# A change to a kernel

A Trainium2 kernel in Tile. Each change is traced through the code before it is run; then its result is given, and at the end why.

## The inputs

From the reference program:

~~~python
kernel_name = 'mk_xattn_seq_d4_seqx_r4_974c2d'
~~~

The reference program's inputs, by name, type and shape:

~~~text
x: float32 [4, 1024, 256]
ctx_1024: float32 [4, 77, 256]
mask_1x1xSxS_bk0: bool [1, 1, 1024, 1024]
L0_xattn_sa_wq: float32 [256, 256]
L0_xattn_sa_bq: float32 [256]
L0_xattn_sa_wk: float32 [256, 256]
L0_xattn_sa_bk: float32 [256]
L0_xattn_sa_wv: float32 [256, 256]
L0_xattn_sa_bv: float32 [256]
L0_xattn_sa_wo: float32 [256, 256]
L0_xattn_sa_bo: float32 [256]
L0_xattn_ca_wq: float32 [256, 256]
L0_xattn_ca_bq: float32 [256]
L0_xattn_ca_wk: float32 [256, 256]
L0_xattn_ca_bk: float32 [256]
L0_xattn_ca_wv: float32 [256, 256]
L0_xattn_ca_bv: float32 [256]
L0_xattn_ca_wo: float32 [256, 256]
L0_xattn_ca_bo: float32 [256]
L0_xattn_ff_w1: float32 [256, 1024]
L0_xattn_ff_b1: float32 [1024]
L0_xattn_ff_w2: float32 [1024, 256]
L0_xattn_ff_b2: float32 [256]
L0_xattn_ln1_g: float32 [256]
L0_xattn_ln1_b: float32 [256]
L0_xattn_ln2_g: float32 [256]
L0_xattn_ln2_b: float32 [256]
L0_xattn_ln3_g: float32 [256]
L0_xattn_ln3_b: float32 [256]
L1_xattn_Wq: float32 [3, 256, 256]
L1_xattn_bq: float32 [3, 256]
L1_xattn_Wk: float32 [3, 256, 256]
L1_xattn_bk: float32 [3, 256]
L1_xattn_Wv: float32 [3, 256, 256]
L1_xattn_bv: float32 [3, 256]
L1_xattn_gamma: float32 [3, 256]
L1_xattn_beta: float32 [3, 256]
L1_xattn_Wff: float32 [3, 256, 256]
L1_xattn_bff: float32 [3, 256]
L2_xattn_Wq: float32 [256, 256]
L2_xattn_bq: float32 [256]
L2_xattn_Wk: float32 [256, 256]
L2_xattn_bk: float32 [256]
L2_xattn_Wv: float32 [256, 256]
L2_xattn_bv: float32 [256]
L2_xattn_Wo: float32 [256, 256]
L2_xattn_bo: float32 [256]
L2_xattn_gamma: float32 [256]
L2_xattn_beta: float32 [256]
L3_xattn_Wq: float32 [256, 256]
L3_xattn_bq: float32 [256]
L3_xattn_Wk: float32 [256, 256]
L3_xattn_bk: float32 [256]
L3_xattn_Wv: float32 [256, 256]
L3_xattn_bv: float32 [256]
L3_xattn_ln_gamma: float32 [256]
L3_xattn_ln_beta: float32 [256]
~~~

## The kernel

This version passes the check below. Parts that the changes do not touch are left out, as marked.

~~~python
from contextlib import ExitStack
import concourse.bass as bass
import concourse.tile as tile
from concourse import mybir
from concourse._compat import with_exitstack
from concourse.bass import ts
from concourse.masks import make_identity
F32 = mybir.dt.float32
BF16 = mybir.dt.bfloat16
U8 = mybir.dt.uint8
AF = mybir.ActivationFunctionType
ALU = mybir.AluOpType
AX = mybir.AxisListType
PSUM = bass.MemoryType.PSUM
P = 128
NB, S, C, SC = 4, 1024, 256, 77
NT = S // P
NC = C // P
G = 4
MASKED = -1.0e30
FLOOR = -1.0e29
NEG = -4294967296.0
LAST = (NT - 2, NT - 1)
class Heads:
    def __init__(self, dh, slot, ka, kb, vw):
        self.dh, self.slot, self.ka, self.kb, self.vw = dh, slot, ka, kb, vw
        self.J = P // slot
        self.n = G * self.J
        self.vs = dh + 1
        self.vcols = self.n * self.vs + vw - self.vs
        self.orows = P if self.J > 1 else vw
H16 = Heads(dh=16, slot=32, ka=16, kb=17, vw=32)
H4 = Heads(dh=64, slot=128, ka=97, kb=97, vw=65)
ATT = ["sa", "ca", "l1_0", "l1_1", "l1_2", "l2", "l3"]
COL_ATT = {n: 8 * i for i, n in enumerate(ATT)}
COL_LN = 8 * len(ATT)
COL_B1 = COL_LN + 12
NCOLS = COL_B1 + 8
ROW = {n: i for i, n in enumerate(ATT)}
NORM = {"l1_0": 0, "l1_1": 1, "l1_2": 2, "l2": 3, "l3": 4}
def run_all(*gens):
    gens = list(gens)
    while gens:
# ... lines 44 to 49 stand in the diff
        self.flip = 0
    def evac(self, out, src, scale=None, bias=None):
        nc = self.nc
        self.flip ^= 1
        if self.flip:
            if scale is None:
                nc.vector.tensor_copy(out, src)
            else:
                nc.vector.tensor_scalar(out, src, scale, bias, ALU.mult, ALU.add)
        elif scale is None:
            nc.scalar.copy(out, src)
        else:
            nc.scalar.activation(out, src, AF.Identity, bias=bias, scale=scale)
    def to_channels(self, dst, src, c, scale=None, bias=None):
        nc = self.nc
        for cc in range(NC):
            pt = self.p1.tile([P, 512], F32, tag="p1", name="pt")
            for i in range(4):
                nc.tensor.transpose(pt[:, ts(i, P)], src[:, i, ts(cc, P)], self.ident)
            self.evac(
                dst[:, cc, ts(c, 512)],
                pt,
                None if scale is None else scale[:, cc : cc + 1],
                None if bias is None else bias[:, cc : cc + 1],
            )
    def moments(self, b):
        nc, x = self.nc, self.x[b]
        mv = self.small.tile([P, NT, 2], F32, tag="mv", name="mv")
        for t in range(NT):
            st = self.small.tile([P, nc.vector.BN_STATS_DIM], F32, tag="st", name="st")
            nc.vector.bn_stats(st, x[:, t, :])
            nc.vector.bn_aggr(mv[:, t, :], st)
        return mv
    def power(self, v, half):
        out = self.small.tile([P, NT], F32, tag="pw", name="pw")
        self.nc.gpsimd.tensor_tensor(out, v, half, ALU.pow)
        return out
    def rsqrt_var(self, mv, eps):
        v = self.small.tile([P, NT], F32, tag="va", name="va")
        self.nc.vector.tensor_scalar(v, mv[:, :, 1], eps, None, ALU.add)
        return self.power(v, self.minus_half)
    def norm_to_channels(self, b, k):
        nc, x = self.nc, self.x[b]
        mv = self.moments(b)
        rstd = self.rsqrt_var(mv, 1e-5)
        hT = self.work.tile([P, NC, S], F32, tag="hT", name="hT", bufs=2)
        for c in range(2):
            xn = self.work.tile([P, 4, C], F32, tag="xn", name="xn", bufs=1)
            for i in range(4):
                t = 4 * c + i
                nc.vector.tensor_scalar(
                    xn[:, i, :], x[:, t, :], mv[:, t, 0:1], rstd[:, t : t + 1], ALU.subtract, ALU.mult
                )
            at = COL_LN + 4 * (k - 1)
            self.to_channels(hT, xn, c, self.cols[:, at : at + 2], self.cols[:, at + 2 : at + 4])
        return hT
    def norm_in_place(self, b, mv, rstd, gb):
        nc, x = self.nc, self.x[b]
        for t in range(NT):
            tmp = self.late.tile([P, C], F32, tag="tmp", name="tmp", bufs=3)
            nc.vector.scalar_tensor_tensor(
                tmp, x[:, t, :], mv[:, t, 0:1], gb[:, 0:C], ALU.subtract, ALU.mult
            )
            nc.vector.scalar_tensor_tensor(
                x[:, t, :], tmp, rstd[:, t : t + 1], gb[:, C : 2 * C], ALU.mult, ALU.add
            )
    def x_to_channels(self, b):
        xT = self.work.tile([P, NC, S], F32, tag="hT", name="hT", bufs=2)
# ... lines 118 to 120 left out
    def project_heads(self, outs, src, w, col, func):
        nc = self.nc
        n = src.shape[-1]
        for g in range(G):
            for c in range(0, n, 512):
                m = min(512, n - c)
                pp = self.p1.tile([P, 512], F32, tag="p1", name="pp")
# ... lines 128 to 135 left out
        for cc in range(NC):
            nc.tensor.matmul(out, srcT[:, cc, tok : tok + n], w[:, cc, :], start=cc == 0, stop=False)
        nc.tensor.matmul(out, self.ones_row[0:1, 0:n], row, start=False, stop=True)
    def new_v(self, pool, h, rows, kt, tag, bufs):
        nc = self.nc
        v = pool.tile([rows, kt, h.vcols], F32, tag=tag, name=tag, bufs=bufs)
        heads = v[:, :, 0 : h.n * h.vs].rearrange("p k (h d) -> p k h d", d=h.vs)
        nc.gpsimd.memset(heads[:, :, :, h.dh : h.vs], 1.0)
        if h.vw > h.vs:
            nc.gpsimd.memset(v[:, :, h.n * h.vs : h.vcols], 0.0)
        return v, heads
    def load_attention(self, name, has_wo):
        nc, t = self.nc, self.t
        got = {}
        kinds = [("wq", 512), ("wk", 512), ("wv", C)] + ([("wo", C)] if has_wo else [])
        for kind, width in kinds:
            w = self.wpool.tile([P, NC, width], F32, tag=kind, name=kind, bufs=2)
            nc.sync.dma_start(out=w, in_=t[f"{name}_{kind}"].rearrange("(cc p) o -> p cc o", p=P))
            got[kind] = w
        rows = self.wpool.tile([1, 2 * C], F32, tag="rows", name="rows", bufs=2)
        nc.sync.dma_start(out=rows, in_=t["rows"][ROW[name] : ROW[name] + 1, :])
        got["bv"], got["bo"] = rows[:, 0:C], rows[:, C : 2 * C]
        if name in NORM:
            gb = self.late.tile([P, 2 * C], F32, tag="gb", name="gb", bufs=2)
            nc.gpsimd.dma_start(out=gb, in_=t["norms"][NORM[name], :].partition_broadcast(P))
            got["gb"] = gb
        got["cq"], got["ck"] = COL_ATT[name], COL_ATT[name] + 4
        return got
    def query(self, w, hT, func):
        qt = [self.work.tile([P, S], F32, tag="QT", name="QT", bufs=G) for _ in range(G)]
        self.project_heads(qt, hT, w["wq"], w["cq"], func)
        return qt
    def keys_values(self, h, w, hT, func):
        nc = self.nc
        kt = [self.work.tile([P, S], F32, tag="KT", name="KT", bufs=G) for _ in range(G)]
        self.project_heads(kt, hT, w["wk"], w["ck"], func)
        v, heads = self.new_v(self.work, h, P, NT, "V", 2)
        for t in range(0, NT, 2):
            pv = self.p1.tile([P, 2, C], F32, tag="p1", name="pv")
            for i in range(2):
                self.tokens_times(pv[:, i, :], hT, (t + i) * P, w["wv"], w["bv"])
            nc.scalar.activation(
                heads[:, t : t + 2, :, 0 : h.dh], pv.rearrange("p k (h d) -> p k h d", d=h.dh), func
            )
        return kt, v
    def context_keys_values(self, h, w, func):
        nc = self.nc
        kt = [self.cross.tile([P, NB * SC], F32, tag="KTc", name="KTc", bufs=G) for _ in range(G)]
        self.project_heads(kt, self.ctxT, w["wk"], w["ck"], func)
        v, heads = self.new_v(self.cross, h, SC, NB, "Vc", 2)
        for b in range(0, NB, 2):
            pv = self.p1.tile([P, 2, C], F32, tag="p1", name="pv")
            for i in range(2):
                self.tokens_times(pv[:SC, i, :], self.ctxT, (b + i) * SC, w["wv"], w["bv"])
            nc.scalar.activation(
                heads[:, b : b + 2, :, 0 : h.dh], pv[:SC].rearrange("p k (h d) -> p k h d", d=h.dh), func
            )
        return kt, v
# ... lines 194 to 200 stand in the diff
            for cc in range(NC):
                nc.tensor.matmul(ps[:, :m], self.ones, srcT[:, cc, c : c + m], start=cc == 0, stop=cc == NC - 1)
            nc.vector.tensor_scalar(m01[:, c : c + m], ps[:, :m], 0.0, None, ALU.not_equal)
        for g in range(G):
            nc.gpsimd.tensor_tensor(kt[g][0:64, :], kt[g][0:64, :], m01[0:64, :n], ALU.mult)
            nc.vector.tensor_scalar(kt[g][96:97, :], m01[96:97, :n], 1.0, -8.0 * NEG, ALU.subtract, ALU.mult)
    def query_mask(self, b):
        nc = self.nc
        s = self.small.tile([P, NT], F32, tag="qs", name="qs")
        nc.vector.tensor_reduce(s, self.x[b], AX.X, ALU.add)
        qm = self.small.tile([P, NT], F32, tag="qm", name="qm")
        nc.vector.tensor_scalar(qm, s, 0.0, None, ALU.not_equal)
        return qm
    def new_shift(self):
        mp = self.work.tile([P, NT, P], F32, tag="mp", name="mp", bufs=2)
        self.nc.gpsimd.memset(mp, 0.0)
        return mp
    def shift_columns(self, h, mp):
        return mp.rearrange("p t (j s) -> p t j s", s=h.slot)[:, :, :, h.dh]
    def shift(self, mp, qt):
        nc = self.nc
        for c in range(2):
            pt = self.p1.tile([P, 512], F32, tag="p1", name="pm")
            for i in range(4):
                nc.tensor.transpose(pt[:, ts(i, P)], mp[:, 4 * c + i, :], self.ident)
            nc.vector.tensor_tensor(qt[:, ts(c, 512)], qt[:, ts(c, 512)], pt, ALU.add)
    def self_maxima(self, h, qt, kt, mask):
        nc = self.nc
        mx = self.small.tile([P, NT, h.J, 2], F32, tag="mx", name="mx", bufs=2)
        for t in range(NT):
            for i, (k, j) in enumerate((k, j) for k in range(2) for j in range(h.J)):
                rows = slice(j * h.slot, j * h.slot + h.ka)
                pa = self.p1.tile([P, 512], F32, tag="p1", name="pa")
                nc.tensor.matmul(pa, qt[rows, ts(t, P)], kt[rows, ts(k, 512)], start=True, stop=True)
                out = mx[:, t, j, k : k + 1]
                if mask is None:
                    nc.vector.tensor_reduce(out, pa, AX.X, ALU.max)
                else:
                    nc.vector.tensor_tensor_reduce(
                        out=pa, in0=pa, in1=mask[:, t, ts(k, 512)], scale=1.0, scalar=FLOOR,
                        op0=ALU.add, op1=ALU.max, accum_out=out,
                    )
                if i % 2:
                    yield
        mp = self.new_shift()
        nc.vector.tensor_reduce(self.shift_columns(h, mp), mx, AX.X, ALU.max, negate=True)
        self.shift(mp, qt)
    def cross_maxima(self, h, qt, kt, b):
        nc = self.nc
        mx = self.small.tile([P, NT, h.J, G], F32, tag="mxc", name="mxc", bufs=2)
        for t in range(NT):
            for j in range(h.J):
                rows = slice(j * h.slot, j * h.slot + h.ka)
                pa = self.p1.tile([P, G, P], F32, tag="p1", name="pa")
# ... lines 255 to 263 left out
    def weigh(self, h, g, qt, kt, v, v_tile, nk, kw, scale, att, mask=None, qm=None):
        nc = self.nc
        for c in range(2):
            po = self.p1.tile([P, 512], F32, tag="p1", name="po")
            for units in self.pairs(h, nk):
                pb = self.pb.tile([P, 2, 512], F32, tag="pb", name="pb")
# ... lines 270 to 272 left out
                for u, (j, k) in enumerate(units):
                    rows = slice(j * h.slot, j * h.slot + h.kb)
# ... lines 275 to 277 left out
                pt = self.work.tile([P, 2, 512], F32, tag="PT", name="PT", bufs=2)
                n = len(units)
                nc.scalar.activation(pt[:kw, :n, :], pb[:kw, :n, :], AF.Exp, scale=scale)
                for u, (j, k) in enumerate(units):
                    at = (g * h.J + j) * h.vs
# ... lines 283 to 287 left out
            ot = self.work.tile([P, 512], F32, tag="OT", name="OT", bufs=2)
            nc.vector.tensor_copy(ot[: h.orows, :], po[: h.orows, :])
            pt = self.p1.tile([P, 4, P], F32, tag="p1", name="pt")
# ... lines 291 to 313 left out
        return self.work.tile([P, NT, C], F32, tag="att", name="att", bufs=1)
    def self_attention(self, h, qt, kt, v, scale, mask_a=None, mask_b=None, qm=None):
        att = self.new_att()
        run_all(self.self_maxima(h, qt[0], kt[0], mask_a))
        for g in range(G):
            gens = [self.weigh(h, g, qt[g], kt[g], v, lambda k: k, NT, P, scale, att, mask_b, qm)]
            if g + 1 < G:
                gens.append(self.self_maxima(h, qt[g + 1], kt[g + 1], mask_a))
            run_all(*gens)
        return att
    def cross_attention(self, h, b, qt, kt, v, scale, qm=None):
        att = self.new_att()
        self.cross_maxima(h, qt, kt, b)
        for g in range(G):
            run_all(self.weigh(h, g, qt[g], kt[g][:, ts(b, SC)], v, lambda k: b, 1, SC, scale, att, None, qm))
        return att
    def add_projected(self, b, att, w):
        nc, x = self.nc, self.x[b]
        aT = self.work.tile([P, NC, S], F32, tag="hT", name="hT", bufs=2)
# ... lines 333 to 335 left out
            pp = self.p1.tile([P, 2, C], F32, tag="p1", name="pp")
# ... lines 337 to 345 left out
        ready = prepare(0)
# ... lines 347 to 353 left out
        late = NT - len(LAST)
        with self.tc.tile_pool(name="kind", bufs=1) as pool:
            ones = pool.tile([P, P], BF16, tag="onesb", name="onesb")
            nc.vector.tensor_copy(ones, self.ones)
            sums = [self.p1.tile([P, 512], F32, tag="p1", name="ps") for _ in range(2)]
# ... lines 359 to 376 left out
            kind = self.small.tile([1, 1], mybir.dt.int32, tag="kind", name="kind", bufs=1)
# ... lines 378 to 383 left out
        kind = self.mask_kind()
# ... lines 385 to 392 left out
            with tc.tile_pool(name="work_f", bufs=1) as self.work:
# ... lines 394 to 397 left out
        with self.tc.tile_pool(name="masks", bufs=1) as pool:
# ... lines 399 to 410 left out
            def attend(b, ready):
                return self.self_attention(H16, *ready, 0.25, *masks)
            self.staged(prepare, attend, lambda b, att: self.add_projected(b, att, w))
    def l0_self_last(self, w):
# ... lines 415 to 422 left out
        at = w["cq"]
# ... lines 424 to 439 left out
            def step(cost, f, *a):
                steps.append((cost, lambda: f(*a)))
# ... lines 442 to 444 left out
                s["hT"] = self.work.tile([P, NC, S], F32, tag="hT", name="hT", bufs=2)
                s["qt"] = [self.work.tile([P, S], F32, tag="QT", name="QT", bufs=2 * G) for _ in range(G)]
                s["kt"] = [self.work.tile([P, nk * P], F32, tag="KT", name="KT", bufs=2 * G) for _ in range(G)]
                s["mx"] = self.small.tile([P, G, NT, h.J], F32, tag="mx", name="mx", bufs=2)
            def norm(c):
                mv, rstd = s["mv"], s["rstd"]
                xn = s["xn"] = self.work.tile([P, 4, C], F32, tag="xn", name="xn", bufs=1)
                for i in range(4):
                    t = 4 * c + i
                    nc.vector.tensor_scalar(
                        xn[:, i, :], x[:, t, :], mv[:, t, 0:1], rstd[:, t : t + 1], ALU.subtract, ALU.mult
                    )
            def turn(c, cc):
                pt = self.p1.tile([P, 512], F32, tag="p1", name="pt")
                for i in range(4):
                    nc.tensor.transpose(pt[:, ts(i, P)], s["xn"][:, i, ts(cc, P)], self.ident)
                col = self.cols
                self.evac(s["hT"][:, cc, ts(c, 512)], pt, col[:, COL_LN + cc : COL_LN + cc + 1],
                          col[:, COL_LN + 2 + cc : COL_LN + 3 + cc])
# ... lines 464 to 466 left out
                pp = self.p1.tile([P, 512], F32, tag="p1", name="pp")
                for cc in range(NC):
                    nc.tensor.matmul(pp, w["wq"][:, cc, ts(g, P)], s["hT"][:, cc, ts(c, 512)], start=cc == 0, stop=cc == NC - 1)
                self.evac(s["qt"][g][:, ts(c, 512)], pp, 1.0, cq[:, g : g + 1])
            def keys(g):
                pp = self.p1.tile([P, 512], F32, tag="p1", name="pp")
                n = nk * P
                for cc in range(NC):
                    nc.tensor.matmul(pp[:, :n], w["wk"][:, cc, ts(g, P)], s["hT"][:, cc, S - n : S], start=cc == 0, stop=False)
                nc.tensor.matmul(pp[:, :n], mark, self.key_row, start=False, stop=True)
                nc.scalar.activation(s["kt"][g], pp[:, :n], AF.Identity, bias=self.cols[:, w["ck"] + g : w["ck"] + g + 1])
            def values():
                v, heads = self.new_v(self.work, h, P, nk, "V", 2)
                s["v"] = v
                pv = self.p1.tile([P, nk, C], F32, tag="p1", name="pv")
                for k in range(nk):
                    for cc in range(NC):
                        nc.tensor.matmul(pv[:, k, :], s["hT"][:, cc, ts(LAST[k], P)], w["wv"][:, cc, :], start=cc == 0, stop=cc == NC - 1)
                nc.vector.tensor_copy(heads[:, :, :, 0 : h.dh], pv.rearrange("p k (h d) -> p k h d", d=h.dh))
            def maxima(g, t):
                pas = [self.p1.tile([P, 2, nk * P], F32, tag="p1", name="pa") for _ in range(h.J)]
# ... lines 488 to 490 left out
                        nc.tensor.matmul(pas[j][:, i, :], s["qt"][g][rows, ts(t + i, P)], s["kt"][g][rows, :], start=True, stop=True)
# ... lines 492 to 496 left out
                pt = self.p1.tile([P, 512], F32, tag="p1", name="pm")
# ... lines 498 to 525 left out
            def turn(c, cc):
                if c == 0 and cc == 0:
                    s["aT"] = self.work.tile([P, NC, S], F32, tag="aT", name="aT", bufs=1)
                pt = self.p1.tile([P, 512], F32, tag="p1", name="pt")
                for i in range(4):
                    nc.tensor.transpose(pt[:, ts(i, P)], att[:, 4 * c + i, ts(cc, P)], self.ident)
                nc.scalar.activation(s["aT"][:, cc, ts(c, 512)], pt, AF.Identity, bias=bv[:, cc : cc + 1])
            def project(t):
                pp = self.p1.tile([P, 2, C], F32, tag="p1", name="pp")
# ... lines 535 to 544 left out
        def attend(b, s, side):
# ... lines 546 to 549 left out
            def pump():
                done[1] += 1
                while side and (done[0] <= total * done[1] / units or done[1] == units):
                    cost, f = side.pop(0)
                    f()
                    done[0] += cost
            def out(g, c, po):
                ot = self.work.tile([P, 512], F32, tag="OT", name="OT", bufs=2)
                nc.vector.tensor_copy(ot, po)
                def rest():
                    pt = self.p1.tile([P, 4, P], F32, tag="p1", name="pt")
# ... lines 561 to 570 left out
            def scores(g, c, k):
                pt = self.work.tile([P, h.J, 512], F32, tag="PT", name="PT", bufs=nk + 1)
                pbs = [self.pb.tile([P, 2, 512], F32, tag="pb", name="pb") for _ in range(2)]
                for j in range(h.J):
                    rows = slice(j * h.slot, j * h.slot + h.dh + 2)
                    nc.tensor.matmul(
                        pbs[j // 2][:, j % 2, :], s["kt"][g][rows, ts(k, P)], s["qt"][g][rows, ts(c, 512)],
                        start=True, stop=True,
                    )
                for i in range(2):
                    nc.scalar.activation(pt[:, 2 * i : 2 * i + 2, :], pbs[i], AF.Exp, scale=0.25)
                return pt
            def weighted(g, c, pts):
                po = self.p1.tile([P, 512], F32, tag="p1", name="po")
                for k in range(nk):
                    for j in range(h.J):
                        col = (g * h.J + j) * h.vs
                        nc.tensor.matmul(
                            po[j * h.slot : (j + 1) * h.slot, :], s["v"][:, k, col : col + h.vw], pts[k][:, j, :],
                            start=k == 0, stop=k == nk - 1,
                        )
                return out(g, c, po)
            last = None
            for g in range(G):
                for c in range(2):
                    pts = [scores(g, c, 0)]
                    rest = weighted(*last) if last else None
                    pump()
                    for k in range(1, nk):
                        pts.append(scores(g, c, k))
                        if rest:
                            rest()
                            rest = None
                        pump()
                    last = (g, c, pts)
            weighted(*last)()
            return att
        states = [{} for _ in range(NB)]
        for _, f in prepare(0, states[0]):
            f()
        before = []
        for b in range(NB):
            side = before + (prepare(b + 1, states[b + 1]) if b + 1 < NB else [])
            att = attend(b, states[b], side)
            before = finish(b, att)
        for _, f in before:
            f()
    def l0_cross(self):
        w = self.load_attention("ca", True)
        kt, v = self.context_keys_values(H16, w, AF.Identity)
        def prepare(b):
            return self.query(w, self.norm_to_channels(b, 2), AF.Identity)
        def attend(b, qt):
            return self.cross_attention(H16, b, qt, kt, v, 0.25)
        self.staged(prepare, attend, lambda b, att: self.add_projected(b, att, w))
    def l0_ff(self):
        nc, t = self.nc, self.t
        nf = 8
        with self.tc.tile_pool(name="ff", bufs=1) as pool:
            w1 = pool.tile([P, NC, nf * P], F32, tag="w1", name="w1")
            nc.sync.dma_start(out=w1, in_=t["ff_w1"].rearrange("(cc p) f -> p cc f", p=P))
            w2 = pool.tile([P, nf, C], F32, tag="w2", name="w2")
            nc.sync.dma_start(out=w2, in_=t["ff_w2"].rearrange("(f p) o -> p f o", p=P))
            b2 = pool.tile([1, C], F32, tag="b2", name="b2")
            nc.sync.dma_start(out=b2, in_=t["ff_b2"])
            for b in range(NB):
                x = self.x[b]
                hT = self.norm_to_channels(b, 3)
                for c in range(2):
                    aT = [self.work.tile([P, 2, 512], F32, tag="KT", name="aT", bufs=G) for _ in range(nf // 2)]
                    for f in range(nf):
                        pp = self.p1.tile([P, 512], F32, tag="p1", name="pp")
                        for cc in range(NC):
                            nc.tensor.matmul(
                                pp, w1[:, cc, ts(f, P)], hT[:, cc, ts(c, 512)], start=cc == 0, stop=cc == NC - 1
                            )
                        nc.scalar.activation(
                            aT[f // 2][:, f % 2, :], pp, AF.Relu, bias=self.cols[:, COL_B1 + f : COL_B1 + f + 1]
                        )
                    for i in range(0, 4, 2):
                        pp = self.p1.tile([P, 2, C], F32, tag="p1", name="pp")
                        for u in range(2):
                            for f in range(nf):
                                nc.tensor.matmul(
                                    pp[:, u, :], aT[f // 2][:, f % 2, ts(i + u, P)], w2[:, f, :], start=f == 0, stop=False
                                )
                            nc.tensor.matmul(pp[:, u, :], self.ones_row, b2, start=False, stop=True)
                        at = slice(4 * c + i, 4 * c + i + 2)
                        nc.vector.tensor_tensor(x[:, at, :], pp, x[:, at, :], ALU.add)
# ... lines 660 to 682 stand in the diff
            mv = self.moments(b)
            va = self.small.tile([P, NT], F32, tag="va", name="va")
            nc.vector.tensor_scalar(va, mv[:, :, 1], C / (C - 1.0), None, ALU.mult)
            std = self.power(va, self.plus_half)
            rstd = self.small.tile([P, NT], F32, tag="rs", name="rs")
            nc.vector.tensor_scalar(rstd, std, 1e-8, None, ALU.add)
            nc.vector.reciprocal(rstd, rstd)
            self.norm_in_place(b, mv, rstd, w["gb"])
            xT = self.x_to_channels(b)
            for t in range(0, NT, 2):
                pp = self.p1.tile([P, 2, C], F32, tag="p1", name="pp")
                for i in range(2):
                    self.tokens_times(pp[:, i, :], xT, (t + i) * P, w["wo"], w["bo"])
                low = self.late.tile([P, 2, C], F32, tag="low", name="low", bufs=2)
                nc.scalar.mul(low, pp, 0.2)
                nc.vector.tensor_tensor(low, pp, low, ALU.max)
                nc.gpsimd.tensor_tensor(x[:, t : t + 2, :], low, x[:, t : t + 2, :], ALU.add)
        self.staged(prepare, attend, finish)
    def last_layer(self, name, scale, eps, has_wo, out=None):
        nc = self.nc
        w = self.load_attention(name, has_wo)
        kt, v = self.context_keys_values(H16, w, AF.Identity)
        def prepare(b):
            return self.query(w, self.x_to_channels(b), AF.Identity)
        def attend(b, qt):
            return self.cross_attention(H16, b, qt, kt, v, scale)
        def finish(b, att):
            if has_wo:
                self.add_projected(b, att, w)
            else:
                self.add_plain(b, att)
            mv = self.moments(b)
            self.norm_in_place(b, mv, self.rsqrt_var(mv, eps), w["gb"])
            if out is not None:
                for c in range(2):
                    nc.sync.dma_start(
                        out=out[b, ts(c, 512), :].rearrange("(t p) c -> p t c", p=P),
# ... lines 720 to 725 stand in the diff
            return ctx.enter_context(tc.tile_pool(name=name, **kw))
        const = pool("const", bufs=1)
        self.wpool = pool("weights", bufs=2)
        self.small = pool("small", bufs=4)
        self.pb = pool("pb", bufs=2, space=PSUM)
        self.p1 = pool("p1", bufs=4, space=PSUM)
        def constant(shape, value, name, dt=F32):
            c = const.tile(shape, dt, tag=name, name=name)
            nc.gpsimd.memset(c, value)
            return c
        self.x = []
        for b in range(NB):
            x = const.tile([P, NT, C], F32, tag=f"x{b}", name=f"x{b}")
            nc.sync.dma_start(out=x, in_=t["x"][b].rearrange("(t p) c -> p t c", p=P))
            self.x.append(x)
        self.cols = const.tile([P, NCOLS], F32, tag="cols", name="cols")
        nc.scalar.dma_start(out=self.cols, in_=t["cols"])
        self.ident = const.tile([P, P], F32, tag="ident", name="ident")
        make_identity(nc, self.ident)
        self.identb = const.tile([P, P], BF16, tag="identb", name="identb")
        nc.vector.tensor_copy(self.identb, self.ident)
        self.ones = constant([P, P], 1.0, "ones")
        self.ones_row = constant([1, P], 1.0, "ones_row")
        self.minus_half = constant([P, NT], -0.5, "minus_half")
        self.plus_half = constant([P, NT], 0.5, "plus_half")
        self.key_row = const.tile([1, len(LAST) * P], BF16, tag="key_row", name="key_row")
        self.ctxT = const.tile([P, NC, NB * SC], F32, tag="ctxT", name="ctxT")
        for b in range(NB):
            cx = self.small.tile([SC, C], F32, tag="cx", name="cx", bufs=2)
            nc.scalar.dma_start(out=cx, in_=t["ctx"][b])
            pt = self.p1.tile([P, NC, P], F32, tag="p1", name="pt")
# ... lines 757 to 770 stand in the diff
def network(ctx: ExitStack, tc: tile.TileContext, t, out):
    Net(ctx, tc, t).run(out)
def kernel(**inputs):
    import numpy as np
    import concourse.bacc as bacc
    from concourse.bass_utils import run_bass_kernel_spmd
    a = {k: np.asarray(v) for k, v in inputs.items()}
    def slots(w, h):
        w = w.reshape(-1, h.n, h.dh)
        out = np.zeros((w.shape[0], h.n, h.slot), np.float32)
        out[:, :, : h.dh] = w
        return out
    def columns(v):
        return v.reshape(-1, P).T
    layers = {}
    for name in ("sa", "ca"):
        p = f"L0_xattn_{name}_"
        layers[name] = (H16, *(a[p + k] for k in ("wq", "bq", "wk", "bk", "wv", "bv", "wo", "bo")), None, None)
    for n in range(3):
        keys = ("Wq", "bq", "Wk", "bk", "Wv", "bv", "Wff", "bff", "gamma", "beta")
        layers[f"l1_{n}"] = (H4, *(a["L1_xattn_" + k][n] for k in keys))
    m = {k: a["L2_xattn_" + k] for k in ("Wq", "bq", "Wk", "bk", "Wv", "bv", "Wo", "bo", "gamma", "beta")}
    layers["l2"] = (H16, *(v.T if k.startswith("W") else v for k, v in m.items()))
# ... lines 794 to 798 left out
    mask = a["mask_1x1xSxS_bk0"].reshape(S, S)
    arrays["mask"], arrays["maskT"] = mask, mask.T
    cols = np.zeros((P, NCOLS), np.float32)
    rows = np.zeros((len(ATT), 2 * C), np.float32)
    norms = np.zeros((len(NORM), 2 * C), np.float32)
    for name, (h, wq, bq, wk, bk, wv, bv, wo, bo, gamma, beta) in layers.items():
        arrays[f"{name}_wq"] = slots(wq, h).reshape(C, 512)
        arrays[f"{name}_wk"] = slots(wk, h).reshape(C, 512)
        arrays[f"{name}_wv"] = wv
        if wo is not None:
            arrays[f"{name}_wo"] = wo
            rows[ROW[name], C:] = bo
        rows[ROW[name], :C] = bv
        q, k = slots(bq, h), slots(bk, h)
        k[:, :, h.dh] = 1.0
        if h is H4:
            q[:, :, 96] = 1.0
        at = COL_ATT[name]
        cols[:, at : at + 4] = columns(q)
        cols[:, at + 4 : at + 8] = columns(k)
        if gamma is not None:
            norms[NORM[name], :C], norms[NORM[name], C:] = gamma, beta
    for n in range(3):
        at = COL_LN + 4 * n
        cols[:, at : at + 2] = columns(a[f"L0_xattn_ln{n + 1}_g"])
        cols[:, at + 2 : at + 4] = columns(a[f"L0_xattn_ln{n + 1}_b"])
# ... lines 825 to 839 left out
~~~

## The check

Each version is built for the chip and then run in the instruction-level simulator with its race detector on. The run must end, and the outputs must be finite and agree with the reference within bounds. A version can fail by a data race, a semaphore race, a deadlock, NaN or inf, wrong values, a read of memory that it has not written, or a refusal by the build. The simulator fills memory that was never written with NaN and refuses most reads of bytes that still belong to an earlier tile. Tile gives a tile its slot at its first write; tiles of one tag take their slots in the order in which the code first writes them, while other ready work may be reordered; a deadlock over slots is found when the kernel is built. The race detector takes semaphore waits and drains, with what follows from them, as order. Queue order serves between TensorE's matmuls and transposes, except in the row-tile case below; on another engine it does not order a compute instruction's write after an earlier compute instruction's read, whatever the distance. It also counts as data races, when nothing orders them, two engines on one PSUM bank and 32-partition quadrant, reads included; two matmuls from different row tiles of one tiling mode into one bank and quadrant; and two Pool instructions in which different Q7 cores both read or both write the same 16 partitions, the cores being counted from each operand's start partition. A wait on an engine's compute instruction covers its earlier compute instructions. Most reads of SBUF or PSUM bytes last written under another tensor's name are refused, padding included.

## Change 1, to the kernel above

~~~diff
--- before.py
+++ after.py
@@ -44,6 +44,274 @@
         for g in list(gens):
             if next(g, StopIteration) is StopIteration:
                 gens.remove(g)
+class Pump:
+    def __init__(self, units, first, second, ready):
+        self.lists = [list(first), list(second)]
+        self.total = [sum(c for c, _ in l) + 1e-6 for l in self.lists]
+        self.done = [0.0, 0.0]
+        self.units, self.n, self.ready = units, 0, ready
+    def __call__(self):
+        self.n += 1
+        while True:
+            some = [i for i in range(2) if self.lists[i] and (i == 0 or self.ready())]
+            share = sum(self.done) / sum(self.total)
+            if not some or (self.n < self.units and share >= self.n / self.units):
+                return
+            i = min(some, key=lambda i: self.done[i] / self.total[i])
+            cost, f = self.lists[i].pop(0)
+            self.done[i] += cost
+            f()
+class Pipe:
+    def __init__(self):
+        self.u = 0
+        self.due = {}
+    def later(self, kind, delay, f):
+        self.due.setdefault((self.u + delay, kind), []).append(f)
+    def call(self, kind):
+        for f in self.due.pop((self.u, kind), []):
+            f()
+    def run(self, items):
+        for _, f in items[0].start():
+            f()
+        before = None
+        for i, item in enumerate(items):
+            first = items[i + 1].start() if i + 1 < len(items) else []
+            second = before.end() if before else []
+            pump = Pump(item.units, first, second, lambda: before is None or before.done)
+            for order, scores in item.attend():
+                if order == "full first":
+                    self.call("full")
+                scores()
+                self.call("full")
+                pump()
+                self.call("col")
+                self.u += 1
+            before = item
+        while self.due:
+            self.call("full")
+            self.call("col")
+            self.u += 1
+        for _, f in before.end():
+            f()
+class Layer4:
+    def __init__(self, net, n):
+        nc, t, work = net.nc, net.t, net.work
+        name = f"l1_{n}"
+        self.w = {}
+        for kind in ("wq", "wk", "wv", "wo"):
+            w = self.w[kind] = net.wpool.tile([P, NC, C], F32, tag=kind, name=kind, bufs=2)
+            src = t[f"{name}_{kind}"].rearrange("(cc p) o -> p cc o", p=P)
+            if kind in ("wq", "wk"):
+                for cc in range(NC):
+                    nc.sync.dma_start(
+                        out=w[:, cc, :].rearrange("p (h d) -> p h d", d=64),
+                        in_=src[:, cc, :].rearrange("p (h s) -> p h s", s=P)[:, :, 0:64],
+                    )
+            else:
+                nc.sync.dma_start(out=w, in_=src)
+        self.bias = work.tile([P, 2, 2], F32, tag="qk_bias", name="qk_bias", bufs=2)
+        for i in range(2):
+            for h in range(4):
+                at = COL_ATT[name] + 4 * i + h
+                nc.sync.dma_start(
+                    out=self.bias[64 * (h % 2) : 64 * (h % 2) + 64, i, h // 2 : h // 2 + 1], in_=t["cols"][0:64, at : at + 1]
+                )
+        nc.vector.tensor_scalar(self.bias[:, 0, :], self.bias[:, 0, :], 0.125, None, ALU.mult)
+        rows = net.wpool.tile([1, 2 * C], F32, tag="rows", name="rows", bufs=2)
+        nc.sync.dma_start(out=rows, in_=t["rows"][ROW[name] : ROW[name] + 1, :])
+        self.rows = net.thirds(rows, 2 * C)
+        self.gb = net.late.tile([P, 2 * C], F32, tag="gb", name="gb", bufs=2)
+        nc.gpsimd.dma_start(out=self.gb, in_=t["norms"][NORM[name], :].partition_broadcast(P))
+class Self4:
+    units = 2 * NT
+    def __init__(self, net, layer, b):
+        self.net, self.l, self.b, self.done = net, layer, b, False
+    def start(self):
+        net, l, b = self.net, self.l, self.b
+        nc, work, x = net.nc, net.work, net.x[b]
+        steps = []
+        def step(cost, f, *a):
+            steps.append((cost, lambda: f(*a)))
+        def new():
+            self.hT = work.tile([P, NC, S], F32, tag="hT", name="hT", bufs=2)
+            self.qt, self.kt = [
+                work.tile([P, 2, S], F32, tag=tag, name=tag, bufs=2) for tag in ("QT", "KT")
+            ]
+            self.v = work.tile([P, NT, C], F32, tag="V", name="V", bufs=2)
+            self.nm = net.small.tile([P, NT, 4], F32, tag="nm", name="nm", bufs=2)
+            self.sums = net.small.tile([P, NT, 4], F32, tag="sums", name="sums", bufs=2)
+            sx = net.small.tile([P, NT], F32, tag="sx", name="sx", bufs=2)
+            nc.vector.tensor_reduce(sx, x, AX.X, ALU.add)
+            self.f = net.small.tile([P, NT], F32, tag="f", name="f", bufs=2)
+            nc.vector.tensor_scalar(self.f, sx, 0.0, None, ALU.not_equal)
+            self.neg = net.small.tile([P, NT], F32, tag="neg", name="neg", bufs=2)
+            nc.vector.tensor_scalar(self.neg, sx, 0.0, MASKED, ALU.is_equal, ALU.mult)
+        def turn(c, cc):
+            pt = net.p1.tile([P, 512], F32, tag="p1", name="pt")
+            for i in range(4):
+                nc.tensor.transpose(pt[:, ts(i, P)], x[:, 4 * c + i, ts(cc, P)], net.ident)
+            net.evac(self.hT[:, cc, ts(c, 512)], pt)
+        def masks():
+            pm = net.p1.tile([P, 512], F32, tag="p1", name="pm")
+            nc.tensor.transpose(pm[:NT, 0:P], self.neg, net.ident)
+            nc.tensor.matmul(pm[:, 256 : 256 + NT], net.ones, self.neg, start=True, stop=True)
+            row8 = net.work.tile([NT, P], BF16, tag="row8", name="row8", bufs=2)
+            nc.vector.tensor_copy(row8, pm[:NT, 0:P])
+            self.row = net.work.tile([1, NT, P], BF16, tag="nrow", name="nrow", bufs=2)
+            nc.sync.dma_start(out=self.row[0:1, :, :], in_=row8)
+            n = net.small.tile([P, 1], F32, tag="n", name="n", bufs=2)
+            nc.vector.tensor_reduce(n, pm[:, 256 : 256 + NT], AX.X, ALU.add)
+            self.less = net.small.tile([P, 1], F32, tag="less", name="less", bufs=2)
+            nc.vector.tensor_scalar(self.less, n, 1.0 / -MASKED, None, ALU.mult)
+        def heads(i, p, c):
+            pp = net.p1.tile([P, 512], F32, tag="p1", name="pp")
+            w = l.w[("wq", "wk")[i]]
+            for cc in range(NC):
+                nc.tensor.matmul(
+                    pp, w[:, cc, ts(p, P)], self.hT[:, cc, ts(c, 512)], start=cc == 0, stop=cc == NC - 1 and i == 0
+                )
+            if i == 1:
+                row = self.row.rearrange("o t p -> o (t p)")
+                nc.tensor.matmul(pp, net.ones_rowb[0:1, :], row[:, ts(c, 512)], start=False, stop=True)
+            out = (self.qt, self.kt)[i][:, p, ts(c, 512)]
+            nc.scalar.activation(out, pp, AF.Relu, bias=l.bias[:, i, p : p + 1], scale=(0.125, 1.0)[i])
+        def values(t):
+            pv = net.p1.tile([P, 2, C], F32, tag="p1", name="pv")
+            for i in range(2):
+                for cc in range(NC):
+                    nc.tensor.matmul(
+                        pv[:, i, :], self.hT[:, cc, ts(t + i, P)], l.w["wv"][:, cc, :], start=cc == 0, stop=False
+                    )
+                nc.tensor.matmul(pv[:, i, :], net.ones_rowb, l.rows[:, 0:C], start=False, stop=True)
+            for i in range(2):
+                nc.scalar.activation(self.v[:, t + i, :], pv[:, i, :], AF.Relu, scale=self.f[:, t + i : t + i + 1])
+        step(0, new)
+        for c in range(2):
+            for cc in range(NC):
+                step(0.45, turn, c, cc)
+        step(0.2, masks)
+        for p in range(2):
+            for c in range(2):
+                for i in (1, 0):
+                    step(1.8, heads, i, p, c)
+        for t in range(0, NT, 2):
+            step(2.0, values, t)
+        return steps
+    def attend(self):
+        for p in range(2):
+            for t in range(NT):
+                yield "full first", lambda: self.scores(p, t)
+    def scores(self, p, t):
+        net = self.net
+        nc = net.nc
+        ss = [net.pb.tile([P, 2, 512], F32, tag="pb", name="ss") for _ in range(2)]
+        for k in range(2):
+            for h in range(2):
+                rows = slice(64 * h, 64 * h + 64)
+                nc.tensor.matmul(
+                    ss[h][:, k, :], self.qt[rows, p, ts(t, P)], self.kt[rows, p, ts(k, 512)], start=True, stop=True
+                )
+        pr = net.work.tile([P, 2, S], F32, tag="PR", name="PR", bufs=2)
+        for h in range(2):
+            at = slice(2 * p + h, 2 * p + h + 1)
+            nc.vector.tensor_reduce(self.nm[:, t, at], ss[h].rearrange("p k n -> p (k n)"), AX.X, ALU.max, negate=True)
+            nc.scalar.activation(
+                pr[:, h, :], ss[h].rearrange("p k n -> p (k n)"), AF.Exp,
+                bias=self.nm[:, t, at], accum_out=self.sums[:, t, at],
+            )
+        net.pipe.later("full", 1, lambda: self.turned(p, t, pr))
+    def turned(self, p, t, pr):
+        net = self.net
+        nc = net.nc
+        if t % 2 == 0:
+            self.pt = [net.work.tile([P, NT, 2 * P], F32, tag="PT", name="PT", bufs=4) for _ in range(2)]
+        pts = self.pt
+        for k in range(0, NT, 4):
+            for h in range(2):
+                pm = net.p1.tile([P, 4, P], F32, tag="p1", name="pm")
+                for i in range(4):
+                    nc.tensor.transpose(pm[:, i, :], pr[:, h, ts(k + i, P)], net.ident)
+                net.evac(pts[h][:, k : k + 4, ts(t % 2, P)], pm)
+        if t % 2:
+            state = []
+            net.pipe.later("col", 0, lambda: self.weighted(p, t, pts, 0, state))
+            net.pipe.later("col", 1, lambda: self.weighted(p, t, pts, 1, state))
+    def weighted(self, p, t, pts, half, state):
+        net = self.net
+        nc = net.nc
+        if half == 0:
+            state.append(net.p1.tile([P, 2 * P], F32, tag="p1", name="po"))
+        po = state[0]
+        for k in range(4 * half, 4 * half + 4):
+            for h in range(2):
+                nc.tensor.matmul(
+                    po[64 * h : 64 * h + 64, :], self.v[:, k, 64 * (2 * p + h) : 64 * (2 * p + h) + 64], pts[h][:, k, :],
+                    start=k == 0, stop=k == NT - 1,
+                )
+        if half:
+            ot = net.work.tile([P, 2 * P], F32, tag="OT", name="OT", bufs=2)
+            net.evac(ot, po)
+            net.pipe.later("full", 1, lambda: self.normal(p, t - 1, ot))
+    def normal(self, p, t, ot):
+        net, x = self.net, self.net.x[self.b]
+        nc = net.nc
+        pt = net.p1.tile([P, 2, P], F32, tag="p1", name="pt")
+        for i in range(2):
+            nc.tensor.transpose(pt[:, i, :], ot[:, ts(i, P)], net.ident)
+        at = (slice(None), slice(t, t + 2), slice(2 * p, 2 * p + 2))
+        e0 = net.small.tile([P, 2, 2], F32, tag="e0", name="e0")
+        nc.scalar.activation(e0, self.nm[at], AF.Exp)
+        r = net.small.tile([P, 2, 2], F32, tag="r4", name="r4")
+        nc.vector.scalar_tensor_tensor(r, e0, self.less[:, 0:1], self.sums[at], ALU.mult, ALU.add)
+        nc.vector.tensor_scalar(r, r, 1e-30, None, ALU.max)
+        nc.vector.reciprocal(r, r)
+        nc.vector.tensor_tensor(r, r, self.f[:, t : t + 2].unsqueeze(2).to_broadcast([P, 2, 2]), ALU.mult)
+        for i in range(2):
+            for h in range(2):
+                out = x[:, t + i, 64 * (2 * p + h) : 64 * (2 * p + h) + 64]
+                nc.vector.scalar_tensor_tensor(out, pt[:, i, ts(h, 64)], r[:, i, h : h + 1], out, ALU.mult, ALU.add)
+        if p == 1 and t == NT - 2:
+            self.done = True
+    def end(self):
+        net, l, b = self.net, self.l, self.b
+        nc, x = net.nc, net.x[b]
+        steps = []
+        def step(cost, f, *a):
+            steps.append((cost, lambda: f(*a)))
+        def norm():
+            mv = net.moments(b)
+            va = net.small.tile([P, NT], F32, tag="va", name="va")
+            nc.vector.tensor_scalar(va, mv[:, :, 1], C / (C - 1.0), None, ALU.mult)
+            std = net.power(va, net.plus_half)
+            rstd = net.small.tile([P, NT], F32, tag="rs", name="rs")
+            nc.vector.tensor_scalar(rstd, std, 1e-8, None, ALU.add)
+            nc.vector.reciprocal(rstd, rstd)
+            net.norm_in_place(b, mv, rstd, l.gb)
+            self.hT = net.work.tile([P, NC, S], F32, tag="hT", name="hT", bufs=2)
+        def turn(c, cc):
+            pt = net.p1.tile([P, 512], F32, tag="p1", name="pt")
+            for i in range(4):
+                nc.tensor.transpose(pt[:, ts(i, P)], x[:, 4 * c + i, ts(cc, P)], net.ident)
+            net.evac(self.hT[:, cc, ts(c, 512)], pt)
+        def forward(t):
+            pp = net.p1.tile([P, 2, C], F32, tag="p1", name="pp")
+            for i in range(2):
+                for cc in range(NC):
+                    nc.tensor.matmul(
+                        pp[:, i, :], self.hT[:, cc, ts(t + i, P)], l.w["wo"][:, cc, :], start=cc == 0, stop=False
+                    )
+                nc.tensor.matmul(pp[:, i, :], net.ones_rowb, l.rows[:, C : 2 * C], start=False, stop=True)
+            low = net.late.tile([P, 2, C], F32, tag="low", name="low", bufs=2)
+            nc.scalar.mul(low, pp, 0.2)
+            nc.vector.tensor_tensor(low, pp, low, ALU.max)
+            nc.gpsimd.tensor_tensor(x[:, t : t + 2, :], low, x[:, t : t + 2, :], ALU.add)
+        step(0, norm)
+        for c in range(2):
+            for cc in range(NC):
+                step(0.45, turn, c, cc)
+        for t in range(0, NT, 2):
+            step(2.0, forward, t)
+        return steps
 class Net:
     def __init__(self, ctx, tc, t):
         self.ctx, self.tc, self.nc, self.t = ctx, tc, tc.nc, t
@@ -194,7 +462,7 @@
     def mask_keys(self, srcT, kt):
         nc = self.nc
         n = srcT.shape[-1]
-        m01 = self.late.tile([P, S], F32, tag="m01", name="m01", bufs=1)
+        m01 = self.work.tile([P, S], F32, tag="m01", name="m01", bufs=1)
         for c in range(0, n, 512):
             m = min(512, n - c)
             ps = self.p1.tile([P, 512], F32, tag="p1", name="ps")
@@ -660,23 +928,16 @@
     def l1_layer(self, n):
         nc = self.nc
         w = self.load_attention(f"l1_{n}", True)
-        if n == 0:
-            ckt, cv = self.context_keys_values(H4, w, AF.Relu)
-            self.mask_keys(self.ctxT, ckt)
+        ckt, cv = self.context_keys_values(H4, w, AF.Relu)
+        self.mask_keys(self.ctxT, ckt)
         def prepare(b):
             qm = self.query_mask(b)
             xT = self.x_to_channels(b)
             qt = self.query(w, xT, AF.Relu)
-            if n == 0:
-                return qt, ckt, cv, qm
-            kt, v = self.keys_values(H4, w, xT, AF.Relu)
-            self.mask_keys(xT, kt)
-            return qt, kt, v, qm
+            return qt, ckt, cv, qm
         def attend(b, ready):
             qt, kt, v, qm = ready
-            if n == 0:
-                return self.cross_attention(H4, b, qt, kt, v, 0.125, qm)
-            return self.self_attention(H4, qt, kt, v, 0.125, qm=qm)
+            return self.cross_attention(H4, b, qt, kt, v, 0.125, qm)
         def finish(b, att):
             x = self.x[b]
             self.add_plain(b, att)
@@ -720,6 +981,26 @@
                         in_=self.x[b][:, 4 * c : 4 * c + 4, :],
                     )
         self.staged(prepare, attend, finish)
+    def thirds(self, row, n):
+        nc = self.nc
+        out = self.work.tile([3, n], BF16, tag="thirds", name="thirds", bufs=2)
+        left = row
+        for i in range(3):
+            part = self.work.tile([1, n], BF16, tag="third", name="third", bufs=1)
+            nc.vector.tensor_copy(part, left)
+            nc.sync.dma_start(out=out[i : i + 1, :], in_=part)
+            if i < 2:
+                rest = self.work.tile([1, n], F32, tag="rest", name="rest", bufs=1)
+                nc.vector.tensor_tensor(rest, left, part, ALU.subtract)
+                left = rest
+        return out
+    def self_layers(self, ns):
+        with self.tc.manual_schedule(engines={mybir.EngineType.PE}):
+            self.ones_rowb = self.work.tile([3, P], BF16, tag="ones_rowb", name="ones_rowb")
+            self.nc.gpsimd.memset(self.ones_rowb, 1.0)
+            for n in ns:
+                layer = Layer4(self, n)
+                self.pipe.run([Self4(self, layer, b) for b in range(NB)])
     def run(self, out):
         nc, tc, ctx, t = self.nc, self.tc, self.ctx, self.t
         def pool(name, **kw):
@@ -757,14 +1038,18 @@
             for cc in range(NC):
                 nc.tensor.transpose(pt[:, cc, 0:SC], cx[:, ts(cc, P)], self.ident[:SC, :SC])
             self.evac(self.ctxT[:, :, ts(b, SC)], pt[:, :, 0:SC])
+        self.pipe = Pipe()
         self.l0_self()
+        with tc.tile_pool(name="work_f", bufs=1) as self.work, tc.tile_pool(name="cross_f", bufs=1) as self.cross:
+            self.l0_cross()
+            self.l0_ff()
+        self.late = pool("late", bufs=1)
+        with tc.tile_pool(name="work_0", bufs=1) as self.work, tc.tile_pool(name="cross_0", bufs=1) as self.cross:
+            self.l1_layer(0)
+        with tc.tile_pool(name="work_1", bufs=1) as self.work:
+            self.self_layers((1, 2))
         self.work = pool("work", bufs=1)
         self.cross = pool("cross", bufs=1)
-        self.l0_cross()
-        self.l0_ff()
-        self.late = pool("late", bufs=1)
-        for n in range(3):
-            self.l1_layer(n)
         self.last_layer("l2", 1.0 / 16.0, 1e-5, True)
         self.last_layer("l3", 0.25, 1e-6, False, out)
 @with_exitstack
~~~

### Trace

1. The diff, hunk by hunk.
 - New `Pump`, `Pipe`: host-side ordering of closures; no memory.
 - `Layer4`: weights in wpool tags wq/wk/wv/wo (bufs=2), `qk_bias` [P,2,2], `rows` [1,512], `thirds`, `gb`.
 - `Self4`: work tags hT, QT, KT, V, row8, nrow, PR, PT, OT; small tags nm, sums, sx, f, neg, n, less, e0, r4, va, rs (and mv, st, pw through `moments` and `power`); late tags low and, through `norm_in_place`, tmp; PSUM tags pb (2 tiles of 2 banks) and p1 (4 banks).
 - `mask_keys`: `m01` moves from late to work.
 - `l1_layer`: keeps only the cross branch.
 - `thirds`: work tags thirds (bufs=2), third (bufs=1), rest (bufs=1). `self_layers`: manual PE schedule, `ones_rowb` [3,P] BF16.
 - `run`: pools work_f/cross_f, work_0/cross_0, work_1, then work and cross.

2. `Layer4` weights. Source `"p (h s) -> p h s", s=P` on 512 columns gives [P,4,128], cut to [P,4,64]; the destination 256 columns give [P,4,64]. Head h sits at columns 64h. For the bias, `at = COL_ATT[name] + 4 * i + h`, rows 0:64, goes to partitions 64(h%2), column h//2: h=0 to 0:64 col 0, h=3 to 64:128 col 1. Eight DMAs fill all of [P,2,2]. The marker entries at row 64 (keys) and 96 (queries) lie outside 0:64. Every byte has a writer before the `tensor_scalar`, and q·0.125 with bias·0.125 under Relu keeps the old scale.

3. Scores. Do two row tiles meet in one bank? For h=0 rows 0:64 go to `ss[0]`, for h=1 rows 64:128 go to `ss[1]`. Each `ss` is [P,2,512] F32, 4 KiB, two banks; two live tiles share none. k=0 and k=1 take separate banks. The next unit's first write waits for the max and the Exp readers to release the slot. pb uses 4 banks, p1 uses 4, 8 in all.

4. `weighted`. Groups for h=0 and h=1 are open together in one `po` bank, both with `start` at k=0. The output partitions are 0:64 and 64:128, so different quadrants; the Trainium skill's PSUM page says `first_mm` clears only the written quadrants of the bank. Half 1 (k=4..7) comes one unit later and accumulates on the same `po`. Between them `turned` writes `pm` tiles and the pump writes pt/pp tiles. With `po` holding one p1 slot, three remain; each of the others is evacuated without needing a later PE instruction. Slots come from a free pool, so no cycle shows here.

5. Closures. `yield "full first", lambda: self.scores(p, t)` closes over the loop names, but `Pipe.run` calls `scores()` before resuming the generator, so (0,0), (0,1), ..., (1,7) are correct. `turned(p, t, pr)` captures a call's own arguments. t=0 makes two PT tiles, t=1 fills the second 128 columns and schedules both halves.

6. Masks. `self.neg` is -1e30 where the row sum is 0. The transpose writes `pm[:8,0:128]`; the ones matmul writes columns 256:264. Its start clears bits, not data, so the transposed bytes survive. Keys: Relu(-1e30 + ...) is 0, the score is 0, and the contribution is exp(-max). `n` is -1e30·count, `less` is -count, and `r = e0*less + sums` removes it. The masked V rows are multiplied by f=0. The algebra agrees with masked softmax. `row8` [8,128] into `self.row[0:1, :, :]` [1,8,128] has the same 1024 elements; whether the DMA builder accepts the differing rank is not shown in the printed lines.

7. `thirds`, run by hand, called with `row` [1,512] F32.
 - i=0: `part0` takes the only "third" slot; `tensor_copy(part0, row)`; DMA to `out[0:1]`; `rest0` takes the only "rest" slot; `tensor_tensor(rest0, row, part0, subtract)`; `left = rest0`.
 - i=1: `part1` first write waits for part0's release. Its accessors are the copy, the DMA and the first subtract, all earlier and finishing. It then holds bf16 of `rest0`. DMA to `out[1:2]`.
 - Still i=1, and `if i < 2` holds: `rest = self.work.tile([1, n], F32, tag="rest", name="rest", bufs=1)` makes `rest1`, then `nc.vector.tensor_tensor(rest, left, part, ALU.subtract)` writes `rest1` and reads `left`, which is `rest0`.
 - i=2: would only read `rest1`.

8. Question: can that second subtract obtain its slot? Tag "rest" has one slot, owned by `rest0`. A tile's release depends on all its accessors; those of `rest0` are its writing subtract, the copy into `part1`, and the second subtract itself. The second subtract is also the first write of `rest1`, which needs the slot. It therefore waits for a release that waits for it. The two are distinct tiles, since `self.work.tile` is called anew; it is not an in-place write of one tile. The explicit `bufs=1` leaves no second slot. Nothing else frees it, and reordering other engines does not help: the cycle is inside a single instruction. `Layer4(self, 1)` calls `net.thirds(rows, 2 * C)` unconditionally, so it is met on the first self layer.

9. Remaining places. `self.rows` has all three partitions written by three DMAs, and `ones_rowb` [3,P] matches K=3 in `values` and `forward`. `m01` is in work_0 when `l1_layer(0)` runs, with `self.late` already opened for `gb`, `tmp` and `low`. Work_1 holds about 16+16+16+16+16+32+2 KiB for hT, QT, KT, V, PR, PT, OT, plus small rows, near 122 KiB; x 32, weights 28, late 11 and smaller constants leave it below 208 KiB. In `normal`, x columns 64(2p+h) are updated while `turn` of the same batch already ran in `start`; the next batch uses another x tile, and `Pump` delays `end` until `before.done`.

10. Weighing. The scores' row tiles, the shared `po` bank and the mask algebra close. The DMA rank in `masks` is an open point without evidence of refusal. The one-slot "rest" tag gives a self-wait certain on every schedule, and such a slot deadlock is found at build. The forecast is a deadlock in `thirds` at i=1.

Verdict before the run: it deadlocks (chance of passing: 4 in 100).

### Result

The version deadlocked.

~~~text
DeadlockException: Deadlock detected!
Tile wk_26622 (needed by I-26623, InstDMACopy from kernel.py::421) is waiting for a slot of tag 'wk' (without tag= or offset=, a tile's tag is its name) of pool 'weights' (bufs=2); all of that tag's slots are held by wk_17867, wk_22241.
Tile wv_26624 (needed by I-26625, InstDMACopy from kernel.py::421) is waiting for a slot of tag 'wv' (without tag= or offset=, a tile's tag is its name) of pool 'weights' (bufs=2); all of that tag's slots are held by wv_17870, wv_22244.
Tile wq_26620 (needed by I-26621, InstDMACopy from kernel.py::421) is waiting for a slot of tag 'wq' (without tag= or offset=, a tile's tag is its name) of pool 'weights' (bufs=2); all of that tag's slots are held by wq_17864, wq_22238.
Tile f_18966 (needed by I-18967, InstTensorScalarPtr from kernel.py::146) is waiting for a slot of tag 'f' (without tag= or offset=, a tile's tag is its name) of pool 'small' (bufs=2); all of that tag's slots are held by f_17910, f_18040.
Tile gb_26630 (needed by I-26631, InstDMACopy from kernel.py::428) is waiting for a slot of tag 'gb' (without tag= or offset=, a tile's tag is its name) of pool 'late' (bufs=2); all of that tag's slots are held by gb_17900, gb_22274.
Tile neg_20052 (needed by I-20053, InstTensorScalarPtr from kernel.py::148) is waiting for a slot of tag 'neg' (without tag= or offset=, a tile's tag is its name) of pool 'small' (bufs=2); all of that tag's slots are held by neg_18042, neg_18968.
Tile rest_17895 (needed by I-17896, InstTensorTensor from kernel.py::994) is waiting for a slot of tag 'rest' (without tag= or offset=, a tile's tag is its name) of pool 'work_1' (bufs=1); all of that tag's slots are held by rest_17890.
Tile wo_26626 (needed by I-26627, InstDMACopy from kernel.py::421) is waiting for a slot of tag 'wo' (without tag= or offset=, a tile's tag is its name) of pool 'weights' (bufs=2); all of that tag's slots are held by wo_17872, wo_22246.
[cut]
~~~

## Trying a fix

Step 8 names this fault: in the message, rest_17895, first written by I-17896, waits for the one slot of 'rest' held by rest_17890, which that same subtract reads. The repair should give the running remainder one tile, updated in place, without more SBUF.

~~~diff
--- before.py
+++ after.py
@@ -986,4 +986,5 @@
         out = self.work.tile([3, n], BF16, tag="thirds", name="thirds", bufs=2)
         left = row
+        rest = self.work.tile([1, n], F32, tag="rest", name="rest", bufs=1)
         for i in range(3):
             part = self.work.tile([1, n], BF16, tag="third", name="third", bufs=1)
@@ -991,5 +992,4 @@
             nc.sync.dma_start(out=out[i : i + 1, :], in_=part)
             if i < 2:
-                rest = self.work.tile([1, n], F32, tag="rest", name="rest", bufs=1)
                 nc.vector.tensor_tensor(rest, left, part, ALU.subtract)
                 left = rest
~~~

The second subtract now reads and writes one element-aligned F32 tile, so it needs no new slot, and SBUF use stays the same. Each third is copied before its subtraction. The waits on `f` and `neg` should clear once `normal` and `masks` run, since neither first write precedes needed PE work that depends on it. A hidden order fault or a race in the new pipeline remains the main risk. Chance of passing: 72 in 100.

The patched version passed the check.

The run confirms that `thirds` no longer deadlocks and that no other fault of the change stops the check; the patched version was not run on a chip. The patch removes the fault and adds no order between the two, as the second subtract already needs the copy that reads `rest`. `bufs=2` on that tag would also end the self-wait, but it needs 2 KiB more, and less than that is left of the about 208 KiB. "neither first write precedes needed PE work" is wrong for both: the transpose in `masks` reads `neg`, and `f` scales the V rows that the matmuls in `weighted` read.

## Why change 1 failed

The deciding rule is that a tile takes its slot at its first write and that a slot is freed only after all accessors of the tile that holds it. It comes from the check's terms and the description of Tile, and the message confirms it. Nothing protected these lines before the change, since `thirds` is new with it.

On a chip. The build stops while the instructions are being ordered, so no program exists and nothing reaches a chip.

The trace in hindsight. The forecast was right, and steps 7 and 8 decided it.

Step 9 has one slip, "near 122 KiB". The large tiles make 114 KiB, and `nrow` 4, `thirds` 2, `rest` 2, `third` 1, `row8` 0.5 and `ones_rowb` 0.25 bring it to 123.75 KiB before padding, to which `qk_bias` adds 32 bytes. The conclusion that it fits is unaffected.

The open doubt in step 6, the DMA from `row8` into `self.row[0:1, :, :]`, is settled for the build and the simulator: the patched version passes with it. The trace named no second fault, and the run showed none.

To carry over. When a loop makes a new tile of a tag with n slots and carries earlier ones forward in a name such as `left`, look at the tiles that hold the n slots when the new one needs one (with `bufs=1`, the previous tile). If the new tile's first write, or work that depends on that write, still uses every one of those tiles, no slot can ever be freed.
